# A change to a kernel

A Trainium2 kernel in Tile. Each change is traced through the code before it is run; then its result is given, and at the end why.

## The inputs

The reference program's inputs, by name, type and shape:

~~~text
L0_attn_hidden_states: float32 [2, 1024, 1024]
L0_attn_Wqkv: float32 [3072, 1024]
L0_attn_q_ln_w: float32 [1024]
L0_attn_q_ln_b: float32 [1024]
L0_attn_k_ln_w: float32 [1024]
L0_attn_k_ln_b: float32 [1024]
L0_attn_Wout: float32 [1024, 1024]
L0_ffn_weight_real: float32 [1024, 1024]
L0_ffn_bias: float32 [1024]
~~~

## The kernel

This version passes the check below.

~~~python
from contextlib import ExitStack
import concourse.bass as bass
import concourse.tile as tile
from concourse import mybir
from concourse.masks import make_identity
from concourse._compat import with_exitstack
FP = mybir.dt.float32
AF = mybir.ActivationFunctionType
ALU = mybir.AluOpType
AX = mybir.AxisListType
N_HEADS = 32
HEAD_DIM = 32
CLIP_QKV = 8.0
ALIBI_BIAS_MAX = 8.0
EPS = 1e-5
MASKED = -3.0e38
@with_exitstack
def parallel_block_kernel(
    ctx: ExitStack,
    tc: tile.TileContext,
    x: bass.AP,
    wqkv_t: bass.AP,
    q_w: bass.AP,
    q_b: bass.AP,
    k_w: bass.AP,
    k_b: bass.AP,
    wout_t: bass.AP,
    wffn_t: bass.AP,
    bias: bass.AP,
    out: bass.AP,
):
    nc = tc.nc
    B, S, D = x.shape
    P = 128
    NT = S // P
    NC = D // P
    HALF = 512
    NH2 = D // HALF
    HG = HALF // HEAD_DIM
    DT = 3
    QK_SCALE = HEAD_DIM ** (-0.5)
    slopes = [2.0 ** (-(h + 1) * ALIBI_BIAS_MAX / N_HEADS) for h in range(N_HEADS)]
    const = ctx.enter_context(tc.tile_pool(name="const", bufs=1))
    kv = ctx.enter_context(tc.tile_pool(name="kv", bufs=1))
    wpool = ctx.enter_context(tc.tile_pool(name="w", bufs=9))
    tok = ctx.enter_context(tc.tile_pool(name="tok", bufs=NT))
    resid = ctx.enter_context(tc.tile_pool(name="resid", bufs=NT))
    work = ctx.enter_context(tc.tile_pool(name="work", bufs=6))
    small = ctx.enter_context(tc.tile_pool(name="small", bufs=4))
    ps_mm = ctx.enter_context(tc.tile_pool(name="ps_mm", bufs=2, space=bass.MemoryType.PSUM))
    ps_tr = ctx.enter_context(tc.tile_pool(name="ps_tr", bufs=2, space=bass.MemoryType.PSUM))
    ps_o = ctx.enter_context(tc.tile_pool(name="ps_o", bufs=2, space=bass.MemoryType.PSUM))
    ident = const.tile([P, P], FP, tag="ident", name="ident")
    make_identity(nc, ident)
    mean_w = const.tile([P, P], FP, tag="mean_w", name="mean_w")
    nc.vector.memset(mean_w, 1.0 / D)
    eps_t = const.tile([P, 1], FP, tag="eps", name="eps_t")
    nc.vector.memset(eps_t, EPS)
    rel = const.tile([P, S], FP, tag="rel", name="rel")
    nc.gpsimd.iota(
        rel,
        pattern=[[1, S]],
        base=-(S - P),
        channel_multiplier=-1,
        allow_small_or_imprecise_dtypes=True,
    )
    nc.gpsimd.affine_select(
        out=rel,
        in_=rel,
        compare_op=ALU.is_ge,
        fill=MASKED,
        base=S - P,
        pattern=[[-1, S]],
        channel_multiplier=1,
    )
    lnp = const.tile([P, 4, NC], FP, tag="lnp", name="lnp")
    for j, src in enumerate((q_w, q_b, k_w, k_b)):
        nc.sync.dma_start(lnp[:, j, :], src)
    lnq = const.tile([P, 2, NC], FP, tag="lnq", name="lnq")
    nc.vector.tensor_scalar(lnq, lnp[:, 0:2, :], QK_SCALE, None, ALU.mult)
    def load_weights(src, e0, what):
        tiles = []
        for c in range(NC):
            w = wpool.tile([P, D], FP, tag="w", name=f"w_{what}_{c}")
            nc.sync.dma_start(w, src[c * P : (c + 1) * P, e0 : e0 + D])
            tiles.append(w)
        return tiles
    def project(lhs, w, what):
        ps = ps_mm.tile([P, D], FP, tag="mm", name=f"mm_{what}")
        for c in range(NC):
            for n in range(NH2):
                nc.tensor.matmul(
                    ps[:, n * HALF : (n + 1) * HALF],
                    lhs[:, c, :],
                    w[c][:, n * HALF : (n + 1) * HALF],
                    start=(c == 0),
                    stop=(c == NC - 1),
                )
        return ps
    def normalize(dst, src, what):
        stats = small.tile([P, NH2, 6], FP, tag="stats", name=f"stats_{what}")
        for n in range(NH2):
            nc.vector.bn_stats(stats[:, n, :], src[:, n * HALF : (n + 1) * HALF])
        mv = small.tile([P, 2], FP, tag="mv", name=f"mv_{what}")
        nc.vector.bn_aggr(mv, stats.rearrange("p n s -> p (n s)"))
        rstd = small.tile([P, 1], FP, tag="rstd", name=f"rstd_{what}")
        nc.scalar.activation(rstd, mv[:, 1:2], AF.Sqrt, bias=eps_t)
        nc.vector.reciprocal(rstd, rstd)
        nc.vector.tensor_scalar(dst, src, mv[:, 0:1], rstd, ALU.subtract, ALU.mult)
    def to_channels(src, put, what):
        for g in range(NC // 4):
            ps = ps_tr.tile([P, 4, P], FP, tag="tr", name=f"tr_{what}_{g}")
            for j in range(4):
                c = g * 4 + j
                nc.tensor.transpose(ps[:, j, :], src[:, c * P : (c + 1) * P], ident)
            put(g * 4, ps)
    for b in range(B):
        w_f = load_weights(wffn_t, 0, f"f{b}")
        bias_bc = work.tile([P, D], FP, tag="oT", name=f"bias_{b}", bufs=1)
        nc.gpsimd.dma_start(bias_bc, bias.partition_broadcast(P))
        xres = [
            resid.tile([P, D], FP, tag="resid", name=f"x_{b}_{t}") for t in range(NT)
        ]
        for t in range(NT):
            nc.gpsimd.dma_start(xres[t], x[b, t * P : (t + 1) * P, :])
        alpha = ps_mm.tile([P, D], FP, tag="mm", name=f"alpha_{b}")
        for c in range(NC):
            aw = work.tile([P, D], FP, tag="raw", name=f"absw_{b}_{c}")
            nc.scalar.activation(aw, w_f[c], AF.Abs)
            for n in range(NH2):
                nc.tensor.matmul(
                    alpha[:, n * HALF : (n + 1) * HALF],
                    mean_w,
                    aw[:, n * HALF : (n + 1) * HALF],
                    start=(c == 0),
                    stop=(c == NC - 1),
                )
        for c in range(NC):
            nc.scalar.activation(w_f[c], w_f[c], AF.Sign)
            nc.vector.tensor_tensor(w_f[c], w_f[c], alpha, ALU.mult)
        xnT = []
        def norm_tile(t):
            xn = work.tile([P, D], FP, tag="raw", name=f"xn_{b}_{t}")
            normalize(xn, xres[t], f"x{b}_{t}")
            xt = tok.tile([P, NC, P], FP, tag="tok", name=f"xnT_{b}_{t}")
            def put(c0, ps):
                if c0 == 0:
                    nc.scalar.copy(xt[:, c0 : c0 + 4, :], ps)
                else:
                    nc.vector.tensor_copy(xt[:, c0 : c0 + 4, :], ps)
            to_channels(xn, put, f"x{b}_{t}")
            xnT.append(xt)
            nc.gpsimd.tensor_tensor(xres[t], xres[t], bias_bc, ALU.add)
        norm_tile(0)
        for t in range(NT):
            if t + 1 < NT:
                norm_tile(t + 1)
            ps = project(xnT[t], w_f, f"f{b}_{t}")
            nc.vector.tensor_tensor(xres[t], xres[t], ps, ALU.add)
        kT = kv.tile([P, NC, S], FP, tag="kT", name=f"kT_{b}")
        v = kv.tile([P, NT, D], FP, tag="v", name=f"v_{b}")
        qT = []
        def qk_tokens(t, w, what):
            ps = project(xnT[t], w, f"{what}{b}_{t}")
            raw = work.tile([P, D], FP, tag="raw", name=f"{what}raw_{b}_{t}")
            nc.vector.tensor_scalar(raw, ps, -CLIP_QKV, CLIP_QKV, ALU.max, ALU.min)
            normalize(raw, raw, f"{what}{b}_{t}")
            return raw
        def k_channels(t, raw):
            def put(c0, ps):
                for j in range(4):
                    c = c0 + j
                    dst = kT[:, c, t * P : (t + 1) * P]
                    sc, bi = lnp[:, 2, c : c + 1], lnp[:, 3, c : c + 1]
                    affine(dst, ps[:, j, :], sc, bi, c0)
            to_channels(raw, put, f"k{b}_{t}")
        def q_channels(t, raw):
            qt = tok.tile([P, NC, P], FP, tag="tok", name=f"qT_{b}_{t}")
            qT.append(qt)
            def put(c0, ps):
                for j in range(4):
                    c = c0 + j
                    sc, bi = lnq[:, 0, c : c + 1], lnq[:, 1, c : c + 1]
                    affine(qt[:, c, :], ps[:, j, :], sc, bi, c0)
            to_channels(raw, put, f"q{b}_{t}")
        def affine(dst, src, sc, bi, c0):
            if c0 == 0:
                nc.scalar.activation(dst, src, AF.Identity, bias=bi, scale=sc)
            else:
                nc.vector.tensor_scalar(dst, src, sc, bi, ALU.mult, ALU.add)
        w_k = load_weights(wqkv_t, D, f"k{b}")
        w_v = load_weights(wqkv_t, 2 * D, f"v{b}")
        w_q = load_weights(wqkv_t, 0, f"q{b}")
        w_o = load_weights(wout_t, 0, f"o{b}")
        pending = None
        for t in range(NT):
            raw = qk_tokens(t, w_k, "k")
            if pending is not None:
                k_channels(*pending)
            pending = (t, raw)
        for t in range(NT):
            ps = project(xnT[t], w_v, f"v{b}_{t}")
            nc.vector.tensor_scalar(
                v[:, t, :], ps, -CLIP_QKV, CLIP_QKV, ALU.max, ALU.min
            )
            if pending is not None:
                k_channels(*pending)
                pending = None
        for t in range(NT):
            raw = qk_tokens(t, w_q, "q")
            if pending is not None:
                q_channels(*pending)
            pending = (t, raw)
        q_channels(*pending)
        state = {}
        def scores(i, h):
            c, r0 = h // 4, HEAD_DIM * (h % 4)
            L = (i + 1) * P
            ps = ps_mm.tile([P, S], FP, tag="mm", name=f"sc_{b}_{i}_{h}")
            for k0 in range(0, L, HALF):
                k1 = min(k0 + HALF, L)
                nc.tensor.matmul(
                    ps[:, k0:k1],
                    qT[i][r0 : r0 + HEAD_DIM, c, :],
                    kT[r0 : r0 + HEAD_DIM, c, k0:k1],
                    start=True,
                    stop=True,
                )
            pr = work.tile([P, S], FP, tag="raw", name=f"pr_{b}_{i}_{h}")
            nc.vector.scalar_tensor_tensor(
                pr[:, :L], rel[:, S - L :], slopes[h], ps[:, :L], ALU.mult, ALU.add
            )
            nmax = small.tile([P, 1], FP, tag="nmax", name=f"nmax_{b}_{i}_{h}")
            nc.vector.tensor_reduce(nmax, pr[:, :L], AX.X, ALU.max, negate=True)
            den = small.tile([P, 1], FP, tag="den", name=f"den_{b}_{i}_{h}")
            nc.scalar.activation(pr[:, :L], pr[:, :L], AF.Exp, bias=nmax, accum_out=den)
            state["pr", i, h] = pr, den
        def normalize_probs(i, h):
            pr, den = state["pr", i, h]
            L = (i + 1) * P
            rden = small.tile([P, 1], FP, tag="rden", name=f"rden_{b}_{i}_{h}")
            nc.vector.reciprocal(rden, den)
            nc.vector.tensor_scalar(pr[:, :L], pr[:, :L], rden, None, ALU.mult)
        def transpose_probs(i, h):
            pr, _ = state.pop(("pr", i, h))
            parts = []
            for g0 in range(0, i + 1, 4):
                n = min(4, i + 1 - g0)
                ps = ps_tr.tile([P, 4, P], FP, tag="tr", name=f"trp_{b}_{i}_{h}_{g0}")
                for j in range(n):
                    kc = g0 + j
                    nc.tensor.transpose(
                        ps[:, j, :], pr[:, kc * P : (kc + 1) * P], ident
                    )
                pT = work.tile([P, 4, P], FP, tag="pT", name=f"pT_{b}_{i}_{h}_{g0}", bufs=4)
                nc.scalar.copy(pT[:, :n, :], ps[:, :n, :])
                parts.append(pT)
            state["pT", i, h] = parts
        def weigh_values(i, h):
            hg, hh = h // HG, h % HG
            r0 = HEAD_DIM * (h % 4)
            parts = state.pop(("pT", i, h))
            if hh == 0:
                state["o", i, hg] = ps_o.tile(
                    [P, NC // NH2, P], FP, tag="o", name=f"o_{b}_{i}_{hg}"
                )
            po = state["o", i, hg]
            for kc in range(i + 1):
                nc.tensor.matmul(
                    po[r0 : r0 + HEAD_DIM, hh // 4, :],
                    v[:, kc, h * HEAD_DIM : (h + 1) * HEAD_DIM],
                    parts[kc // 4][:, kc % 4, :],
                    start=(kc == 0),
                    stop=(kc == i),
                )
            if hh == HG - 1:
                if hg == 0:
                    state["oT", i] = work.tile(
                        [P, NC, P], FP, tag="oT", name=f"oT_{b}_{i}", bufs=1
                    )
                g0 = hg * (NC // NH2)
                nc.vector.tensor_copy(
                    state["oT", i][:, g0 : g0 + NC // NH2, :],
                    state.pop(("o", i, hg)),
                )
        def finish(i, h):
            if h == N_HEADS - 1:
                ps = project(state.pop(("oT", i)), w_o, f"o{b}_{i}")
                nc.vector.tensor_tensor(xres[i], xres[i], ps, ALU.add)
                nc.gpsimd.dma_start(out[b, i * P : (i + 1) * P, :], xres[i])
        items = [(i, h) for i in range(NT) for h in range(N_HEADS)]
        stages = (
            (0, scores),
            (1, normalize_probs),
            (DT, transpose_probs),
            (DT + 1, weigh_values),
            (DT + 2, finish),
        )
        for n in range(len(items) + stages[-1][0]):
            for behind, stage in stages:
                if 0 <= n - behind < len(items):
                    stage(*items[n - behind])
_OUT = ((2, 1024, 1024), "float32")
def kernel(**inputs):
    import numpy as _np
    import concourse.bacc as _bacc
    import concourse.tile as _tile
    from concourse import mybir as _mybir
    from concourse.bass_utils import run_bass_kernel_spmd as _run
    def given(name):
        return _np.asarray(inputs[name])
    def columns(name):
        return _np.ascontiguousarray(given(name).reshape(-1, 128).T)
    def transposed(name):
        return _np.ascontiguousarray(given(name).T)
    laid = {
        "x": _np.ascontiguousarray(given("L0_attn_hidden_states")),
        "wqkv_t": transposed("L0_attn_Wqkv"),
        "q_w": columns("L0_attn_q_ln_w"),
        "q_b": columns("L0_attn_q_ln_b"),
        "k_w": columns("L0_attn_k_ln_w"),
        "k_b": columns("L0_attn_k_ln_b"),
        "wout_t": transposed("L0_attn_Wout"),
        "wffn_t": transposed("L0_ffn_weight_real"),
        "bias": _np.ascontiguousarray(given("L0_ffn_bias")),
    }
    nc = _bacc.Bacc("TRN2", target_bir_lowering=False, num_devices=1)
    arrays, args = {}, []
    for name, a in laid.items():
        arrays[f"in_{name}_dram"] = a
        args.append(
            nc.dram_tensor(
                f"in_{name}_dram", a.shape, _mybir.dt.from_np(a.dtype), kind="ExternalInput"
            ).ap()
        )
    shape, dtype = _OUT
    args.append(
        nc.dram_tensor(
            "out_dram", shape, _mybir.dt.from_np(_np.dtype(dtype)), kind="ExternalOutput"
        ).ap()
    )
    with _tile.TileContext(nc) as tc:
        parallel_block_kernel(tc, *args)
    r = _run(nc, [arrays], core_ids=[0])
    return r.results[0]["out_dram"]
~~~

## The check

Each version is built for the chip and then run in the instruction-level simulator with its race detector on. The run must end, and the outputs must be finite and agree with the reference within bounds. A version can fail by a data race, a semaphore race, a deadlock, NaN or inf, wrong values, a read of memory that it has not written, or a refusal by the build. The simulator fills memory that was never written with NaN and refuses most reads of bytes that still belong to an earlier tile. Tile gives a tile its slot at its first write; tiles of one tag take their slots in the order in which the code first writes them, while other ready work may be reordered; a deadlock over slots is found when the kernel is built. The race detector takes semaphore waits and drains, with what follows from them, as order. Queue order serves between TensorE's matmuls and transposes, except in the row-tile case below; on another engine it does not order a compute instruction's write after an earlier compute instruction's read, whatever the distance. It also counts as data races, when nothing orders them, two engines on one PSUM bank and 32-partition quadrant, reads included; two matmuls from different row tiles of one tiling mode into one bank and quadrant; and two Pool instructions in which different Q7 cores both read or both write the same 16 partitions, the cores being counted from each operand's start partition. A wait on an engine's compute instruction covers its earlier compute instructions. Most reads of SBUF or PSUM bytes last written under another tensor's name are refused, padding included.

## Change 1, to the kernel above

~~~diff
--- before.py
+++ after.py
@@ -5,6 +5,8 @@
 from concourse.masks import make_identity
 from concourse._compat import with_exitstack
 FP = mybir.dt.float32
+FR = mybir.dt.float32r
+BF = mybir.dt.bfloat16
 AF = mybir.ActivationFunctionType
 ALU = mybir.AluOpType
 AX = mybir.AxisListType
@@ -14,6 +16,7 @@
 ALIBI_BIAS_MAX = 8.0
 EPS = 1e-5
 MASKED = -3.0e38
+LOWEST = -3.4e38
 @with_exitstack
 def parallel_block_kernel(
     ctx: ExitStack,
@@ -36,270 +39,568 @@
     NC = D // P
     HALF = 512
     NH2 = D // HALF
-    HG = HALF // HEAD_DIM
-    DT = 3
+    G = 4
+    NQB = S // HALF
+    NQ = HALF // P
+    LEAD = 3
+    RING = 18
+    RATE_1, RATE_2 = 1.08, 0.75
     QK_SCALE = HEAD_DIM ** (-0.5)
     slopes = [2.0 ** (-(h + 1) * ALIBI_BIAS_MAX / N_HEADS) for h in range(N_HEADS)]
+    ctx.enter_context(tc.manual_schedule())
     const = ctx.enter_context(tc.tile_pool(name="const", bufs=1))
-    kv = ctx.enter_context(tc.tile_pool(name="kv", bufs=1))
-    wpool = ctx.enter_context(tc.tile_pool(name="w", bufs=9))
-    tok = ctx.enter_context(tc.tile_pool(name="tok", bufs=NT))
-    resid = ctx.enter_context(tc.tile_pool(name="resid", bufs=NT))
-    work = ctx.enter_context(tc.tile_pool(name="work", bufs=6))
+    big = ctx.enter_context(tc.tile_pool(name="big", bufs=1))
+    wpool = ctx.enter_context(tc.tile_pool(name="w", bufs=RING))
+    group = ctx.enter_context(tc.tile_pool(name="group", bufs=3))
+    work = ctx.enter_context(tc.tile_pool(name="work", bufs=2))
     small = ctx.enter_context(tc.tile_pool(name="small", bufs=4))
-    ps_mm = ctx.enter_context(tc.tile_pool(name="ps_mm", bufs=2, space=bass.MemoryType.PSUM))
-    ps_tr = ctx.enter_context(tc.tile_pool(name="ps_tr", bufs=2, space=bass.MemoryType.PSUM))
-    ps_o = ctx.enter_context(tc.tile_pool(name="ps_o", bufs=2, space=bass.MemoryType.PSUM))
+    dram = ctx.enter_context(tc.tile_pool(name="dram", bufs=2, space=bass.MemoryType.DRAM))
+    ps_s = ctx.enter_context(tc.tile_pool(name="ps_s", bufs=5, space=bass.MemoryType.PSUM))
+    ps_f = ctx.enter_context(tc.tile_pool(name="ps_f", bufs=2, space=bass.MemoryType.PSUM))
+    ps_o = ctx.enter_context(tc.tile_pool(name="ps_o", bufs=1, space=bass.MemoryType.PSUM))
     ident = const.tile([P, P], FP, tag="ident", name="ident")
     make_identity(nc, ident)
+    ident_b = const.tile([P, P], BF, tag="ident_b", name="ident_b")
+    nc.vector.tensor_copy(ident_b, ident)
+    ones_b = const.tile([P, P], BF, tag="ones_b", name="ones_b")
+    nc.vector.memset(ones_b, 1.0)
     mean_w = const.tile([P, P], FP, tag="mean_w", name="mean_w")
     nc.vector.memset(mean_w, 1.0 / D)
     eps_t = const.tile([P, 1], FP, tag="eps", name="eps_t")
     nc.vector.memset(eps_t, EPS)
+    NO = NT
     rel = const.tile([P, S], FP, tag="rel", name="rel")
-    nc.gpsimd.iota(
-        rel,
-        pattern=[[1, S]],
-        base=-(S - P),
-        channel_multiplier=-1,
-        allow_small_or_imprecise_dtypes=True,
-    )
-    nc.gpsimd.affine_select(
-        out=rel,
-        in_=rel,
-        compare_op=ALU.is_ge,
-        fill=MASKED,
-        base=S - P,
-        pattern=[[-1, S]],
-        channel_multiplier=1,
-    )
+    behind = const.tile([P, P], FP, tag="behind", name="behind")
+    pos = const.tile([P, G, NT], FP, tag="pos", name="pos")
+    off = const.tile([P, NO], FP, tag="off", name="off")
+    kpos = const.tile([P, N_HEADS, NO], FP, tag="kpos", name="kpos")
+    steep = const.tile([P, N_HEADS, 1], FP, tag="steep", name="steep")
+    inv_q = const.tile([P, NC], FP, tag="inv_q", name="inv_q")
     lnp = const.tile([P, 4, NC], FP, tag="lnp", name="lnp")
-    for j, src in enumerate((q_w, q_b, k_w, k_b)):
-        nc.sync.dma_start(lnp[:, j, :], src)
     lnq = const.tile([P, 2, NC], FP, tag="lnq", name="lnq")
-    nc.vector.tensor_scalar(lnq, lnp[:, 0:2, :], QK_SCALE, None, ALU.mult)
-    def load_weights(src, e0, what):
-        tiles = []
+    alpha = const.tile([P, D], FP, tag="alpha", name="alpha")
+    shift_b = const.tile([P, NT, P], BF, tag="shift", name="shift_b")
+    bias_bc = const.tile([P, D], FP, tag="bias_bc", name="bias_bc")
+    def constants():
+        nc.gpsimd.iota(
+            rel,
+            pattern=[[1, S]],
+            base=-(S - P),
+            channel_multiplier=-1,
+            allow_small_or_imprecise_dtypes=True,
+        )
+        nc.gpsimd.affine_select(
+            out=rel,
+            in_=rel,
+            compare_op=ALU.is_ge,
+            fill=MASKED,
+            base=S - P,
+            pattern=[[-1, S]],
+            channel_multiplier=1,
+        )
+        nc.vector.memset(behind, 0.0)
+        nc.gpsimd.affine_select(
+            out=behind,
+            in_=behind,
+            compare_op=ALU.is_ge,
+            fill=MASKED,
+            base=0,
+            pattern=[[1, P]],
+            channel_multiplier=-1,
+        )
+        nc.gpsimd.iota(
+            pos,
+            pattern=[[0, G * NQB], [P, NT // NQB]],
+            base=-(HALF // 2),
+            channel_multiplier=1,
+            allow_small_or_imprecise_dtypes=True,
+        )
+        nc.gpsimd.iota(
+            off,
+            pattern=[[P, NO]],
+            base=-(NT - NT // NQB) * P - HALF // 2,
+            channel_multiplier=1,
+            allow_small_or_imprecise_dtypes=True,
+        )
+        for h in range(N_HEADS):
+            nc.gpsimd.tensor_scalar(kpos[:, h, :], off, slopes[h], None, ALU.mult)
+            nc.vector.memset(steep[:, h, :], 1.0 / slopes[h])
+            r0 = HEAD_DIM * (h % G)
+            nc.vector.memset(
+                inv_q[r0 : r0 + HEAD_DIM, h // G : h // G + 1], QK_SCALE / slopes[h]
+            )
+        for j, src in enumerate((q_w, q_b, k_w, k_b)):
+            nc.sync.dma_start(lnp[:, j, :], src)
+        for j in range(2):
+            nc.vector.tensor_tensor(lnq[:, j, :], lnp[:, j, :], inv_q, ALU.mult)
+        nc.gpsimd.memset(shift_b, 0.0)
+        nc.gpsimd.dma_start(bias_bc, bias.partition_broadcast(P))
+    stream = []
+    for b in range(B):
+        for what, e0 in (("k", D), ("q", 0), ("v", 2 * D)):
+            stream.append((f"{what}{b}", wqkv_t, e0))
+    stream.append(("f", wffn_t, 0))
+    stream.append(("o", wout_t, 0))
+    W = {}
+    to_load = [
+        (what, src, e0, n, c)
+        for what, src, e0 in stream
+        for n in range(NH2)
+        for c in range(NC)
+    ]
+    def load_weights(count):
+        for _ in range(min(count, len(to_load))):
+            what, src, e0, n, c = to_load.pop(0)
+            w = wpool.tile([P, HALF], FP, tag="w", name=f"w_{what}_{n}_{c}")
+            nc.sync.dma_start(
+                w, src[c * P : (c + 1) * P, e0 + n * HALF : e0 + (n + 1) * HALF]
+            )
+            W[what, n, c] = w
+    done = set()
+    sides = []
+    def advance_sides():
+        for s in list(sides):
+            if next(s, None) is None:
+                sides.remove(s)
+    def io_tile(name):
+        return work.tile([P, D], FP, tag="io", name=name, bufs=5)
+    def raw_tile(name):
+        return work.tile([P, D], FP, tag="raw", name=name, bufs=3)
+    def fill_tile(name):
+        return ps_f.tile([P, HALF], FP, tag="f", name=name)
+    def tokens(t):
+        return slice(t * P, (t + 1) * P)
+    def half(n):
+        return slice(n * HALF, (n + 1) * HALF)
+    kd, qd, vd, od, xd, part = ({} for _ in range(6))
+    for b in range(B):
+        for what, d in (("k", kd), ("q", qd), ("o", od), ("x", xd)):
+            d[b] = dram.tile([NC, P, S], FP, tag=f"{what}d", name=f"{what}d_{b}")
+        vd[b] = dram.tile([S, D], FP, tag="vd", name=f"vd_{b}")
+        part[b] = dram.tile([S, D], FP, tag="part", name=f"part_{b}")
+    def products(ps, lhs, what, n, last):
         for c in range(NC):
-            w = wpool.tile([P, D], FP, tag="w", name=f"w_{what}_{c}")
-            nc.sync.dma_start(w, src[c * P : (c + 1) * P, e0 : e0 + D])
-            tiles.append(w)
-        return tiles
-    def project(lhs, w, what):
-        ps = ps_mm.tile([P, D], FP, tag="mm", name=f"mm_{what}")
-        for c in range(NC):
-            for n in range(NH2):
-                nc.tensor.matmul(
-                    ps[:, n * HALF : (n + 1) * HALF],
-                    lhs[:, c, :],
-                    w[c][:, n * HALF : (n + 1) * HALF],
-                    start=(c == 0),
-                    stop=(c == NC - 1),
-                )
-        return ps
-    def normalize(dst, src, what):
+            nc.tensor.matmul(
+                ps, lhs[:, c, :], W[what, n, c], start=(c == 0), stop=(c == NC - 1)
+            )
+            if last:
+                load_weights(1)
+            if c % 2 == 1 and c < NC - 1:
+                yield True
+    def stats_of(src, what):
         stats = small.tile([P, NH2, 6], FP, tag="stats", name=f"stats_{what}")
         for n in range(NH2):
-            nc.vector.bn_stats(stats[:, n, :], src[:, n * HALF : (n + 1) * HALF])
+            nc.vector.bn_stats(stats[:, n, :], src[:, half(n)])
+        return stats
+    def spread(stats, what):
         mv = small.tile([P, 2], FP, tag="mv", name=f"mv_{what}")
         nc.vector.bn_aggr(mv, stats.rearrange("p n s -> p (n s)"))
         rstd = small.tile([P, 1], FP, tag="rstd", name=f"rstd_{what}")
-        nc.scalar.activation(rstd, mv[:, 1:2], AF.Sqrt, bias=eps_t)
-        nc.vector.reciprocal(rstd, rstd)
-        nc.vector.tensor_scalar(dst, src, mv[:, 0:1], rstd, ALU.subtract, ALU.mult)
-    def to_channels(src, put, what):
-        for g in range(NC // 4):
-            ps = ps_tr.tile([P, 4, P], FP, tag="tr", name=f"tr_{what}_{g}")
-            for j in range(4):
-                c = g * 4 + j
-                nc.tensor.transpose(ps[:, j, :], src[:, c * P : (c + 1) * P], ident)
-            put(g * 4, ps)
-    for b in range(B):
-        w_f = load_weights(wffn_t, 0, f"f{b}")
-        bias_bc = work.tile([P, D], FP, tag="oT", name=f"bias_{b}", bufs=1)
-        nc.gpsimd.dma_start(bias_bc, bias.partition_broadcast(P))
-        xres = [
-            resid.tile([P, D], FP, tag="resid", name=f"x_{b}_{t}") for t in range(NT)
-        ]
+        nc.scalar.activation(rstd, mv[:, 1:2], AF.Ln, bias=eps_t)
+        nc.scalar.activation(rstd, rstd, AF.Exp, scale=-0.5)
+        return mv, rstd
+    def transposed(src, c0, what):
+        ps = ps_f.tile([P, 4, P], FP, tag="f", name=f"tr_{what}_{c0}")
+        for j in range(4):
+            nc.tensor.transpose(
+                ps[:, j, :], src[:, (c0 + j) * P : (c0 + j + 1) * P], ident
+            )
+        return ps
+    xT = {}
+    xin = {}
+    def load_x(b, t):
+        xin[b, t] = io_tile(f"x_{b}_{t}")
+        nc.sync.dma_start(xin[b, t], x[b, tokens(t), :])
+    def layernorm(b, t):
+        what = f"x{b}_{t}"
+        if t == 0:
+            xT[b] = big.tile([P, NC, S], FP, tag="big", name=f"xT_{b}")
+        src = xin.pop((b, t))
+        stats = stats_of(src, what)
+        mv, rstd = spread(stats, what)
+        yield True
+        xn = raw_tile(f"xn_{b}_{t}")
+        nc.vector.tensor_scalar(
+            xn, src, mv[:, 0:1], rstd, ALU.subtract, ALU.mult
+        )
+        yield True
+        for c0 in range(0, NC, 4):
+            ps = transposed(xn, c0, what)
+            dst = xT[b][:, c0 : c0 + 4, tokens(t)]
+            if c0 == 0:
+                nc.scalar.copy(dst, ps)
+            else:
+                nc.vector.tensor_copy(dst, ps)
+            if c0 == 0:
+                yield True
+        nc.gpsimd.dma_start(
+            xd[b][:, :, tokens(t)].rearrange("c p s -> p c s"), xT[b][:, :, tokens(t)]
+        )
+    def clip(dst, ps):
+        nc.vector.tensor_scalar(dst, ps, -CLIP_QKV, CLIP_QKV, ALU.max, ALU.min)
+    def to_channels(what, b, t, raw, par, at, d):
+        name = f"{what}{b}_{t}"
+        stats = stats_of(raw, name)
+        mv, rstd = spread(stats, name)
+        yield True
+        yield True
+        nc.vector.tensor_scalar(raw, raw, mv[:, 0:1], rstd, ALU.subtract, ALU.mult)
+        yield True
+        dst = work.tile([P, NC, P], FP, tag="io", name=f"{what}T_{b}_{t}", bufs=5)
+        for c0 in range(0, NC, 4):
+            tr = transposed(raw, c0, name)
+            for c in range(c0, c0 + 4):
+                sc, bi = par[:, at, c : c + 1], par[:, at + 1, c : c + 1]
+                if c0 == 0:
+                    nc.scalar.activation(
+                        dst[:, c, :], tr[:, c - c0, :], AF.Identity, bias=bi, scale=sc
+                    )
+                else:
+                    nc.vector.tensor_scalar(
+                        dst[:, c, :], tr[:, c - c0, :], sc, bi, ALU.mult, ALU.add
+                    )
+            if c0 == 0:
+                yield True
+        nc.gpsimd.dma_start(d[b][:, :, tokens(t)].rearrange("c p s -> p c s"), dst)
+        if t == NT - 1:
+            done.add((what, b))
+    def keys_or_queries(what, b):
+        par, at, d = (lnp, 2, kd) if what == "k" else (lnq, 0, qd)
+        if what == "k":
+            load_x(b, 0)
+            if b == 0:
+                load_weights(RING)
+            load_x(b, 1)
+            for _ in layernorm(b, 0):
+                yield True
         for t in range(NT):
-            nc.gpsimd.dma_start(xres[t], x[b, t * P : (t + 1) * P, :])
-        alpha = ps_mm.tile([P, D], FP, tag="mm", name=f"alpha_{b}")
-        for c in range(NC):
-            aw = work.tile([P, D], FP, tag="raw", name=f"absw_{b}_{c}")
-            nc.scalar.activation(aw, w_f[c], AF.Abs)
+            if what == "k" and t + 1 < NT:
+                sides.append(layernorm(b, t + 1))
+                if t + 2 < NT:
+                    load_x(b, t + 2)
+            raw = raw_tile(f"{what}raw_{b}_{t}")
+            lhs = xT[b][:, :, tokens(t)]
             for n in range(NH2):
+                ps = fill_tile(f"mm_{what}{b}_{t}_{n}")
+                yield from products(ps, lhs, f"{what}{b}", n, t == NT - 1)
+                clip(raw[:, half(n)], ps)
+                yield True
+            sides.append(to_channels(what, b, t, raw, par, at, d))
+    def values(b):
+        for t in range(NT):
+            dst = io_tile(f"v_{b}_{t}")
+            for n in range(NH2):
+                ps = fill_tile(f"mm_v{b}_{t}_{n}")
+                yield from products(
+                    ps, xT[b][:, :, tokens(t)], f"v{b}", n, t == NT - 1
+                )
+                clip(dst[:, half(n)], ps)
+                yield True
+            nc.gpsimd.dma_start(vd[b][tokens(t), :], dst)
+        done.add(("v", b))
+    def binary_linear():
+        sg = big.tile([P, NC, D], FR, tag="big", name="sg")
+        for n in range(NH2):
+            ps = fill_tile(f"ps_a_{n}")
+            for c in range(NC):
+                w = W["f", n, c]
+                aw = raw_tile(f"absw_{n}_{c}")
+                nc.vector.scalar_tensor_tensor(
+                    aw[:, :HALF], w, -1.0, w, ALU.mult, ALU.max
+                )
+                nc.scalar.activation(sg[:, c, half(n)], w, AF.Sign)
+                load_weights(1)
                 nc.tensor.matmul(
-                    alpha[:, n * HALF : (n + 1) * HALF],
-                    mean_w,
-                    aw[:, n * HALF : (n + 1) * HALF],
-                    start=(c == 0),
-                    stop=(c == NC - 1),
+                    ps, mean_w, aw[:, :HALF], start=(c == 0), stop=(c == NC - 1)
                 )
-        for c in range(NC):
-            nc.scalar.activation(w_f[c], w_f[c], AF.Sign)
-            nc.vector.tensor_tensor(w_f[c], w_f[c], alpha, ALU.mult)
-        xnT = []
-        def norm_tile(t):
-            xn = work.tile([P, D], FP, tag="raw", name=f"xn_{b}_{t}")
-            normalize(xn, xres[t], f"x{b}_{t}")
-            xt = tok.tile([P, NC, P], FP, tag="tok", name=f"xnT_{b}_{t}")
-            def put(c0, ps):
-                if c0 == 0:
-                    nc.scalar.copy(xt[:, c0 : c0 + 4, :], ps)
-                else:
-                    nc.vector.tensor_copy(xt[:, c0 : c0 + 4, :], ps)
-            to_channels(xn, put, f"x{b}_{t}")
-            xnT.append(xt)
-            nc.gpsimd.tensor_tensor(xres[t], xres[t], bias_bc, ALU.add)
-        norm_tile(0)
+                yield True
+            nc.vector.tensor_copy(alpha[:, half(n)], ps)
+        every = [(b, t) for b in range(B) for t in range(NT)]
+        ready = {}
+        def prepare(b, t):
+            xt = work.tile([P, NC, P], FP, tag="io", name=f"xt_{b}_{t}", bufs=5)
+            nc.sync.dma_start(xt, xd[b][:, :, tokens(t)].rearrange("c p s -> p c s"))
+            xr = io_tile(f"xr_{b}_{t}")
+            nc.sync.dma_start(xr, x[b, tokens(t), :])
+            yield True
+            nc.gpsimd.tensor_tensor(xr, xr, bias_bc, ALU.add)
+            hl = []
+            for c0 in range(0, NC, 4):
+                two = work.tile(
+                    [P, 2, 4, P], FR, tag="hl", name=f"hl_{b}_{t}_{c0}", bufs=3
+                )
+                high, low = two[:, 0, :, :], two[:, 1, :, :]
+                whole = xt[:, c0 : c0 + 4, :]
+                nc.vector.tensor_copy(high, whole)
+                nc.vector.tensor_tensor(low, whole, high.bitcast(FP), ALU.subtract)
+                hl.append(two)
+                ready[b, t] = xr, hl
+                yield True
+        for _ in prepare(*every[0]):
+            pass
+        for a, (b, t) in enumerate(every):
+            xr, hl = ready.pop((b, t))
+            if a + 1 < len(every):
+                sides.append(prepare(*every[a + 1]))
+            fo = raw_tile(f"fo_{b}_{t}")
+            for n in range(NH2):
+                ps = fill_tile(f"mm_f{b}_{t}_{n}")
+                for m in range(2 * NC):
+                    c = m // 2
+                    nc.tensor.matmul(
+                        ps,
+                        hl[c // 4][:, m % 2, c % 4, :],
+                        sg[:, c, half(n)],
+                        start=(m == 0),
+                        stop=(m == 2 * NC - 1),
+                    )
+                    if m == 7:
+                        yield True
+                nc.vector.tensor_tensor(
+                    fo[:, half(n)], ps, alpha[:, half(n)], ALU.mult
+                )
+                yield True
+            nc.gpsimd.tensor_tensor(xr, xr, fo, ALU.add)
+            nc.gpsimd.dma_start(part[b][tokens(t), :], xr)
+    def output(b):
+        ot, xr = {}, {}
+        def load(t):
+            ot[t] = work.tile([P, NC, P], FP, tag="io", name=f"ot_{b}_{t}", bufs=5)
+            nc.sync.dma_start(ot[t], od[b][:, :, tokens(t)].rearrange("c p s -> p c s"))
+            xr[t] = io_tile(f"po_{b}_{t}")
+            nc.sync.dma_start(xr[t], part[b][tokens(t), :])
+        load(0)
         for t in range(NT):
             if t + 1 < NT:
-                norm_tile(t + 1)
-            ps = project(xnT[t], w_f, f"f{b}_{t}")
-            nc.vector.tensor_tensor(xres[t], xres[t], ps, ALU.add)
-        kT = kv.tile([P, NC, S], FP, tag="kT", name=f"kT_{b}")
-        v = kv.tile([P, NT, D], FP, tag="v", name=f"v_{b}")
-        qT = []
-        def qk_tokens(t, w, what):
-            ps = project(xnT[t], w, f"{what}{b}_{t}")
-            raw = work.tile([P, D], FP, tag="raw", name=f"{what}raw_{b}_{t}")
-            nc.vector.tensor_scalar(raw, ps, -CLIP_QKV, CLIP_QKV, ALU.max, ALU.min)
-            normalize(raw, raw, f"{what}{b}_{t}")
-            return raw
-        def k_channels(t, raw):
-            def put(c0, ps):
-                for j in range(4):
-                    c = c0 + j
-                    dst = kT[:, c, t * P : (t + 1) * P]
-                    sc, bi = lnp[:, 2, c : c + 1], lnp[:, 3, c : c + 1]
-                    affine(dst, ps[:, j, :], sc, bi, c0)
-            to_channels(raw, put, f"k{b}_{t}")
-        def q_channels(t, raw):
-            qt = tok.tile([P, NC, P], FP, tag="tok", name=f"qT_{b}_{t}")
-            qT.append(qt)
-            def put(c0, ps):
-                for j in range(4):
-                    c = c0 + j
-                    sc, bi = lnq[:, 0, c : c + 1], lnq[:, 1, c : c + 1]
-                    affine(qt[:, c, :], ps[:, j, :], sc, bi, c0)
-            to_channels(raw, put, f"q{b}_{t}")
-        def affine(dst, src, sc, bi, c0):
-            if c0 == 0:
-                nc.scalar.activation(dst, src, AF.Identity, bias=bi, scale=sc)
-            else:
-                nc.vector.tensor_scalar(dst, src, sc, bi, ALU.mult, ALU.add)
-        w_k = load_weights(wqkv_t, D, f"k{b}")
-        w_v = load_weights(wqkv_t, 2 * D, f"v{b}")
-        w_q = load_weights(wqkv_t, 0, f"q{b}")
-        w_o = load_weights(wout_t, 0, f"o{b}")
-        pending = None
-        for t in range(NT):
-            raw = qk_tokens(t, w_k, "k")
-            if pending is not None:
-                k_channels(*pending)
-            pending = (t, raw)
-        for t in range(NT):
-            ps = project(xnT[t], w_v, f"v{b}_{t}")
-            nc.vector.tensor_scalar(
-                v[:, t, :], ps, -CLIP_QKV, CLIP_QKV, ALU.max, ALU.min
-            )
-            if pending is not None:
-                k_channels(*pending)
-                pending = None
-        for t in range(NT):
-            raw = qk_tokens(t, w_q, "q")
-            if pending is not None:
-                q_channels(*pending)
-            pending = (t, raw)
-        q_channels(*pending)
-        state = {}
-        def scores(i, h):
-            c, r0 = h // 4, HEAD_DIM * (h % 4)
-            L = (i + 1) * P
-            ps = ps_mm.tile([P, S], FP, tag="mm", name=f"sc_{b}_{i}_{h}")
-            for k0 in range(0, L, HALF):
-                k1 = min(k0 + HALF, L)
-                nc.tensor.matmul(
-                    ps[:, k0:k1],
-                    qT[i][r0 : r0 + HEAD_DIM, c, :],
-                    kT[r0 : r0 + HEAD_DIM, c, k0:k1],
-                    start=True,
-                    stop=True,
+                load(t + 1)
+            for n in range(NH2):
+                ps = fill_tile(f"mm_o{b}_{t}_{n}")
+                yield from products(ps, ot[t], "o", n, False)
+                dst = xr[t][:, half(n)]
+                nc.vector.tensor_tensor(dst, dst, ps, ALU.add)
+                yield True
+            nc.gpsimd.dma_start(out[b, tokens(t), :], xr[t])
+    def before_attention():
+        for b in range(B):
+            yield from keys_or_queries("k", b)
+            yield from keys_or_queries("q", b)
+            yield from values(b)
+        done.add("projected")
+        yield from binary_linear()
+        done.add("binary")
+    pieces = {"now": before_attention(), "due": 0.0}
+    def fill(count):
+        pieces["due"] += count
+        while pieces["due"] >= 1.0:
+            pieces["due"] -= 1.0
+            if pieces["now"] is not None and next(pieces["now"], None) is None:
+                pieces["now"] = None
+            advance_sides()
+    def fill_until(what):
+        while what not in done:
+            fill(1)
+    st = {}
+    def load_keys(b, g):
+        for what, d in (("k", kd), ("q", qd)):
+            tile_ = group.tile([P, S], FP, tag=what, name=f"{what}g_{b}_{g}")
+            nc.sync.dma_start(tile_, d[b][g])
+            st[what, b, g] = tile_
+    def load_values(b, g):
+        v = group.tile([P, NT, P], FP, tag="v", name=f"vg_{b}_{g}", bufs=2)
+        nc.sync.dma_start(
+            v, vd[b].rearrange("(t p) d -> p t d", p=P)[:, :, g * P : (g + 1) * P]
+        )
+        st["v", b, g] = v
+    def open_group(b, g):
+        for what in ("mx", "nm", "den"):
+            st[what, b, g] = small.tile(
+                [P, G, NT], FP, tag=what, name=f"{what}_{b}_{g}", bufs=2
+            )
+    def first_scores(b, g, i, k0):
+        L = (i + 1) * P
+        n = min(HALF, L - k0)
+        q, k = st["q", b, g], st["k", b, g]
+        for j in range(G):
+            r = slice(32 * j, 32 * j + 32)
+            ps = ps_s.tile([P, HALF], FP, tag="s", name=f"s1_{b}_{g}_{i}_{k0}_{j}")
+            nc.tensor.matmul(
+                ps[:, :n], q[r, tokens(i)], k[r, k0 : k0 + n], start=True, stop=True
+            )
+            st["s1", j] = ps
+        for j in range(G):
+            ps = st.pop(("s1", j))
+            if k0 == 0:
+                st["pr", b, g, i, j] = work.tile(
+                    [P, S], FP, tag="pr", name=f"pr_{b}_{g}_{i}_{j}", bufs=5
                 )
-            pr = work.tile([P, S], FP, tag="raw", name=f"pr_{b}_{i}_{h}")
-            nc.vector.scalar_tensor_tensor(
-                pr[:, :L], rel[:, S - L :], slopes[h], ps[:, :L], ALU.mult, ALU.add
-            )
-            nmax = small.tile([P, 1], FP, tag="nmax", name=f"nmax_{b}_{i}_{h}")
-            nc.vector.tensor_reduce(nmax, pr[:, :L], AX.X, ALU.max, negate=True)
-            den = small.tile([P, 1], FP, tag="den", name=f"den_{b}_{i}_{h}")
-            nc.scalar.activation(pr[:, :L], pr[:, :L], AF.Exp, bias=nmax, accum_out=den)
-            state["pr", i, h] = pr, den
-        def normalize_probs(i, h):
-            pr, den = state["pr", i, h]
-            L = (i + 1) * P
-            rden = small.tile([P, 1], FP, tag="rden", name=f"rden_{b}_{i}_{h}")
-            nc.vector.reciprocal(rden, den)
-            nc.vector.tensor_scalar(pr[:, :L], pr[:, :L], rden, None, ALU.mult)
-        def transpose_probs(i, h):
-            pr, _ = state.pop(("pr", i, h))
-            parts = []
-            for g0 in range(0, i + 1, 4):
-                n = min(4, i + 1 - g0)
-                ps = ps_tr.tile([P, 4, P], FP, tag="tr", name=f"trp_{b}_{i}_{h}_{g0}")
-                for j in range(n):
-                    kc = g0 + j
-                    nc.tensor.transpose(
-                        ps[:, j, :], pr[:, kc * P : (kc + 1) * P], ident
-                    )
-                pT = work.tile([P, 4, P], FP, tag="pT", name=f"pT_{b}_{i}_{h}_{g0}", bufs=4)
-                nc.scalar.copy(pT[:, :n, :], ps[:, :n, :])
-                parts.append(pT)
-            state["pT", i, h] = parts
-        def weigh_values(i, h):
-            hg, hh = h // HG, h % HG
-            r0 = HEAD_DIM * (h % 4)
-            parts = state.pop(("pT", i, h))
-            if hh == 0:
-                state["o", i, hg] = ps_o.tile(
-                    [P, NC // NH2, P], FP, tag="o", name=f"o_{b}_{i}_{hg}"
+            pr = st["pr", b, g, i, j]
+            o0 = S - L + k0
+            m = st["mx", b, g][:, j, i : i + 1]
+            nc.vector.tensor_tensor_reduce(
+                out=pr[:, k0 : k0 + n],
+                in0=ps[:, :n],
+                in1=rel[:, o0 : o0 + n],
+                scale=slopes[g * G + j],
+                scalar=LOWEST if k0 == 0 else m,
+                op0=ALU.add,
+                op1=ALU.max,
+                accum_out=m,
+            )
+        if k0 + n < L:
+            return None
+        nm = st["nm", b, g]
+        nc.vector.tensor_scalar(nm[:, :, i], st["mx", b, g][:, :, i], -1.0, None, ALU.mult)
+        def sums():
+            for j in range(G):
+                pr = st.pop(("pr", b, g, i, j))
+                nc.scalar.activation(
+                    pr[:, :L],
+                    pr[:, :L],
+                    AF.Exp,
+                    bias=nm[:, j, i : i + 1],
+                    accum_out=st["den", b, g][:, j, i : i + 1],
                 )
-            po = state["o", i, hg]
-            for kc in range(i + 1):
-                nc.tensor.matmul(
-                    po[r0 : r0 + HEAD_DIM, hh // 4, :],
-                    v[:, kc, h * HEAD_DIM : (h + 1) * HEAD_DIM],
-                    parts[kc // 4][:, kc % 4, :],
-                    start=(kc == 0),
-                    stop=(kc == i),
-                )
-            if hh == HG - 1:
-                if hg == 0:
-                    state["oT", i] = work.tile(
-                        [P, NC, P], FP, tag="oT", name=f"oT_{b}_{i}", bufs=1
-                    )
-                g0 = hg * (NC // NH2)
-                nc.vector.tensor_copy(
-                    state["oT", i][:, g0 : g0 + NC // NH2, :],
-                    state.pop(("o", i, hg)),
-                )
-        def finish(i, h):
-            if h == N_HEADS - 1:
-                ps = project(state.pop(("oT", i)), w_o, f"o{b}_{i}")
-                nc.vector.tensor_tensor(xres[i], xres[i], ps, ALU.add)
-                nc.gpsimd.dma_start(out[b, i * P : (i + 1) * P, :], xres[i])
-        items = [(i, h) for i in range(NT) for h in range(N_HEADS)]
-        stages = (
-            (0, scores),
-            (1, normalize_probs),
-            (DT, transpose_probs),
-            (DT + 1, weigh_values),
-            (DT + 2, finish),
-        )
-        for n in range(len(items) + stages[-1][0]):
-            for behind, stage in stages:
-                if 0 <= n - behind < len(items):
-                    stage(*items[n - behind])
+        return sums
+    def shifts(b, g):
+        nm, den = st.pop(("nm", b, g)), st.pop(("den", b, g))
+        st.pop(("mx", b, g))
+        nc.scalar.activation(den, den, AF.Ln)
+        yield True
+        sh = small.tile([P, G, NT], FP, tag="sh", name=f"sh_{b}_{g}", bufs=2)
+        nc.vector.tensor_tensor(sh, nm, den, ALU.subtract)
+        nc.vector.tensor_tensor(sh, sh, steep[:, g * G : (g + 1) * G, :].to_broadcast([P, G, NT]), ALU.mult)
+        nc.vector.tensor_tensor(sh, sh, pos, ALU.subtract)
+        sb = shift_b.rearrange("p i (j r) -> p j i r", j=G)
+        for n in range(3):
+            nc.vector.tensor_copy(sb[:, :, :, n], sh)
+            if n < 2:
+                nc.vector.tensor_tensor(sh, sh, sb[:, :, :, n], ALU.subtract)
+        yield True
+        ps = ps_f.tile([P, NT, P], BF, tag="f", name=f"trs_{b}_{g}")
+        for i in range(NT):
+            nc.tensor.transpose(ps[:, i, :], shift_b[:, i, :], ident_b)
+        rows = small.tile([P, S], BF, tag="rows", name=f"rows_{b}_{g}", bufs=2)
+        nc.vector.tensor_copy(rows, ps.rearrange("p i q -> p (i q)"))
+        st["rows", b, g] = rows
+    def second_scores(b, g, qb, kt):
+        q0 = max(kt * P, qb * HALF)
+        n = (qb + 1) * HALF - q0
+        q, k, rows = st["q", b, g], st["k", b, g], st["rows", b, g]
+        banks = [
+            ps_s.tile([P, HALF], FP, tag="s", name=f"s2_{b}_{g}_{qb}_{kt}_{j}")
+            for j in range(G)
+        ]
+        for j in range(G):
+            r = slice(32 * j, 32 * j + 32)
+            nc.tensor.matmul(
+                banks[j][:, :n], k[r, tokens(kt)], q[r, q0 : q0 + n], start=True, stop=False
+            )
+        for j in range(G):
+            r = slice(32 * j, 32 * j + 3)
+            nc.tensor.matmul(
+                banks[j][:, :n], ones_b[r, :], rows[r, q0 : q0 + n], start=False, stop=True
+            )
+        a = kt - qb * NQ + NT - NQ
+        for j in range(G):
+            if q0 == kt * P:
+                nc.vector.tensor_tensor(banks[j][:, :P], banks[j][:, :P], behind, ALU.add)
+        for j in range(G):
+            h = g * G + j
+            pT = work.tile(
+                [P, HALF], FP, tag="pT", name=f"pT_{b}_{g}_{qb}_{kt}_{j}", bufs=8
+            )
+            nc.scalar.activation(
+                pT[:, :n],
+                banks[j][:, :n],
+                AF.Exp,
+                bias=kpos[:, h, a : a + 1],
+                scale=slopes[h],
+            )
+            st["pT", j] = pT
+    def weigh_values(b, g, qb, kt):
+        q0 = max(kt * P, qb * HALF)
+        n = (qb + 1) * HALF - q0
+        last = (qb + 1) * NQ - 1
+        if kt == 0:
+            st["o"] = ps_o.tile([P, HALF], FP, tag="o", name=f"o_{b}_{g}_{qb}")
+        po = st["o"]
+        v = st["v", b, g]
+        for j in range(G):
+            nc.tensor.matmul(
+                po[32 * j : 32 * j + 32, HALF - n :],
+                v[:, kt, 32 * j : 32 * j + 32],
+                st.pop(("pT", j))[:, :n],
+                start=(kt == 0),
+                stop=(kt == last),
+            )
+        if kt == last:
+            ot = work.tile([P, HALF], FP, tag="ot", name=f"o_{b}_{g}_{qb}")
+            nc.vector.tensor_copy(ot, st.pop("o"))
+            nc.gpsimd.dma_start(od[b][g][:, half(qb)], ot)
+            if (g, qb) == (NC - 1, NQB - 1):
+                done.add(("o", b))
+    first, second = [], []
+    groups = [(b, g) for b in range(B) for g in range(NC)]
+    for b, g in groups:
+        for i in range(NT):
+            for k0 in range(0, (i + 1) * P, HALF):
+                first.append((b, g, i, k0))
+        for qb in range(NQB):
+            for kt in range((qb + 1) * NQ):
+                second.append((b, g, qb, kt))
+    per = len(first) // len(groups)
+    lead = per + LEAD
+    steps = len(first) + lead + 1
+    fill(6)
+    constants()
+    fill_until(("q", 0))
+    load_keys(0, 0)
+    fill(20)
+    sums, chains = None, []
+    turn = B * per * NC // B + lead
+    for n in range(steps):
+        u, m = n // per, n - lead
+        if n % per == per - 4 and u + 1 < len(groups):
+            if groups[u + 1][1] == 0:
+                fill_until(("q", groups[u + 1][0]))
+            load_keys(*groups[u + 1])
+        if n % per == 1 and 0 < u <= len(groups):
+            fill_until(("v", groups[u - 1][0]))
+            load_values(*groups[u - 1])
+        if n == turn + 2:
+            rest = pieces["now"]
+            def after(rest=rest):
+                if rest is not None:
+                    yield from rest
+                yield from output(0)
+                done.add("output")
+            pieces["now"] = after()
+        rate = RATE_1 if n < turn else RATE_2
+        if n < len(first):
+            if n % per == 0:
+                open_group(*groups[u])
+            held = first_scores(*first[n])
+            if sums is not None:
+                sums()
+            sums = held
+        elif sums is not None:
+            sums()
+            sums = None
+        for c in list(chains):
+            if next(c, None) is None:
+                chains.remove(c)
+        if n % per == 0 and 0 < u <= len(groups):
+            chains.append(shifts(*groups[u - 1]))
+            next(chains[-1])
+        fill(rate)
+        if 0 <= m - 1 < len(second):
+            weigh_values(*second[m - 1])
+        if 0 <= m < len(second):
+            second_scores(*second[m])
+        fill(rate)
+    fill_until("output")
+    for _ in output(1):
+        advance_sides()
 _OUT = ((2, 1024, 1024), "float32")
 def kernel(**inputs):
     import numpy as _np
~~~

### Trace

1. Hunks in order.
   - Constants: `FR`, `BF`, `LOWEST` are added.
   - Pools: `big`(1), `w`(18), `group`(3), `work`, `small`, DRAM pool; PSUM `ps_s`(5), `ps_f`(2), `ps_o`(1); `manual_schedule()`.
   - Setup: `constants()` fills `rel`, `behind`, `pos`, `off`, `kpos`, `steep`, `inv_q`, `lnp`, `lnq`, `shift_b`, `bias_bc`.
   - Weights: a ring of half-width tiles from `to_load`.
   - Projections: generators `keys_or_queries`, `values`, `binary_linear`, `output`, with `sides`; results go through DRAM tiles.
   - Attention: `first_scores`, `shifts`, `second_scores`, `weigh_values`, and a driver of 208 steps.

2. PSUM: 5+2+1 = 8 banks. `trs` is [128,8,128] bf16 = 2048 bytes, one bank.

3. SBUF bytes per partition.
   - const: 512+256+256+512+32+4096+512+128+32+1024+128+32+128+64+4096+2048+4096 = 17952.
   - big 32768; w 18·2048 = 36864; group k,q 24576 and v 8192.
   - work: io 20480, raw 12288, hl 12288, pr 20480, pT 16384, ot 4096.
   - small: 256+128+128+768+256+4096 = 5632.
   - The sum is 212000. The Trainium skill puts 224 KiB less 16 KiB of scratch at about 208 KiB. It fits by about 800; the old kernel needed 211040.

4. Weight ring. Stream k0,q0,v0,k1,q1,v1,f,o has 16 tiles each, 128 in all. `load_weights(RING)` issues 18. Each `load_weights(1)` follows the last matmul on one tile (`t == NT - 1`), so load 18 takes tile 0's slot after its last reader. After v1, 18+96 = 114 are issued, leaving 14; `binary_linear` asks 16 times, after both readers of `w`, and `min` caps it. The o tiles all land before `output`.

5. `big` has one slot. xT_1 is first written in `layernorm(1,0)`, after every v0 matmul and the `xd` store; `sg` follows the v1 matmuls. No later reader of the old tile remains.

6. `raw`, 3 slots. A token has 8 yields. `to_channels(t-1)` ends at advance 5, `layernorm(t+1)` at 4, and kraw_t is first clipped in the fourth `next`. Live then: kraw_{t-1}, xn_{t+1}, kraw_t, exactly 3. Layernorm ends at advance 4, before products of t+1 read xT. `io` holds at most 4 of 5.

7. `hl`, 3 slots. For item a the yields fall after n=0 m=7, n=0 end, n=1 m=7, n=1 end. `prepare(a+1)` writes its first hl tile at advance 2 (third slot) and its second at advance 3. The slot needed then is hl[a][0], whose last reader is n=1 m=7, already emitted. It fits with nothing to spare.

8. `ps_f`, 2 slots: a filling matmul bank stays open over yields, while each side's transpose is emptied in the same advance. One spare bank is always available.

9. `pr`, 5 slots: can this deadlock? At n=0, four pr tiles are written. At n=1 `first_scores` writes pr_1_0 in slot 5; pr_1_1 needs pr_0_0's slot, whose last reader is the Exp in `sums()`, called after `held = first_scores(...)`. In source order eight tiles are live. By engine: VectorE waits at pr_1_1 for ScalarE's Exp; that Exp needs pr_0_0 and `nm` of i=0, both earlier on VectorE, and a free ScalarE. No ScalarE instruction lies between that depends on the blocked reduces. So per-engine order has no cycle; each Exp frees one slot and VectorE proceeds. For i≥4, (5,0) before `sums` of i=4 has the same shape. Only a scheduler holding every engine to one global order would stick. How `manual_schedule` orders engines is not printed.

10. Driver, per = 12, lead = 15. Keys of u+1 load at n=12u+8; group u-2's last `second_scores` is at n=12u+2, so three slots serve. Values of u-1 load at 12u+1, first used at 12u+4; two slots serve. `shifts(u-1)` runs at 12u (Ln, after the last `sums()`), 12u+1 and 12u+2; `rows` is first read at 12u+3. `st.pop` of den comes after `sums()` used it. At the end m reaches 192, so second[191] is weighed.

11. Names and DRAM reads. `fill_until(("q", 0))` precedes `load_keys(0, 0)`, `fill_until(("v", ...))` precedes `load_values`. The last od_0 write is at n=turn, `output(0)` starts no earlier than turn+2, and `yield from rest` puts all `part` writes first. `constants()` comes after six pieces; `lnq` and the k rows of `lnp` are first read later, in `to_channels`. The PSUM tile and `ot` share the name `o_{b}_{g}_{qb}`; they lie in different pools and memories, and no printed line makes that a refusal.

12. PSUM rules. In `first_scores` and `second_scores` row tile j has its own tile. The K=3 matmul starts at partition 32j, the same row tile as its partner, and accumulates with `start=False` on the same columns. A reused bank was emptied by VectorE or ScalarE first. `weigh_values` uses column tiles in separate quadrants with K=128; kt=0 covers 512 columns. The Trainium skill has the first flag clear bits per bank and quadrant, so the four groups do not disturb each other.

13. Arithmetic. q carries QK_SCALE/slope; (ps+rel)·slope gives the old logits. rel at column S-L+k is k-q. `off[a]`, a = kt-4qb+4 in 0..7, is k-512qb-256; `pos` is q-512qb-256; the difference is k-q. `sh` = (-max-ln den)/slope - q in three bf16 parts keeps about 24 bits. The masked -3e38 is finite, its scaled Exp is 0. rstd as exp(-0.5·ln(var+eps)) is equal. High/low FR with exact signs, alpha applied after the sum, preserves the linear layer.

14. Legality. Each VectorE op has at most one PSUM tensor input; Pool touches only SBUF; FR operands are written as FR. `accum_out=m` with `scalar=m` is a pointer read of the same column, carrying the maximum over k0.

15. Forecast: pass. The riskiest new access is the write of pr_1_1 into a slot still awaiting its Exp; it closes through `nm` and the earlier reduces preceding it on VectorE. Should the builder allot slots in strict global order, the failure would be a deadlock at build. Next come the spare bytes, about 800.

Verdict before the run: it passes the check (chance of passing: 70 in 100).

### Result

The version passed the check.

## Why change 1 passed

A near version deadlocked:

~~~text
DeadlockException: Deadlock detected!
Tile tr_x1_4_4_2715 (needed by I-2716, InstMatmult from kernel.py::208) is waiting for a slot of tag 'f' of pool 'ps_f' (bufs=2); all of that tag's slots are held by mm_k1_3_0_2593, tr_k1_2_0_2709.
If the tiles on a line above must be live at the same time, raise bufs= for their tag or give some of them another tag.
  line 642, in kernel: with _tile.TileContext(nc) as tc:
~~~

From that version to this one (the hunks that bear on the fault; 8 others are left out):

~~~diff
--- before.py
+++ after.py
@@ -189,5 +186,5 @@
             if last:
                 load_weights(1)
-            if c % 2 == 1:
+            if c % 2 == 1 and c < NC - 1:
                 yield True
     def stats_of(src, what):
@@ -230,5 +227,4 @@
         for c0 in range(0, NC, 4):
             ps = transposed(xn, c0, what)
-            yield True
             dst = xT[b][:, c0 : c0 + 4, tokens(t)]
             if c0 == 0:
@@ -236,4 +232,6 @@
             else:
                 nc.vector.tensor_copy(dst, ps)
+            if c0 == 0:
+                yield True
         nc.gpsimd.dma_start(
             xd[b][:, :, tokens(t)].rearrange("c p s -> p c s"), xT[b][:, :, tokens(t)]
@@ -241,7 +239,6 @@
     def clip(dst, ps):
         nc.vector.tensor_scalar(dst, ps, -CLIP_QKV, CLIP_QKV, ALU.max, ALU.min)
-    def to_channels(what, b, t, raw, ps, par, at, d):
+    def to_channels(what, b, t, raw, par, at, d):
         name = f"{what}{b}_{t}"
-        clip(raw[:, half(1)], ps)
         stats = stats_of(raw, name)
         mv, rstd = spread(stats, name)
@@ -253,5 +250,4 @@
         for c0 in range(0, NC, 4):
             tr = transposed(raw, c0, name)
-            yield True
             for c in range(c0, c0 + 4):
                 sc, bi = par[:, at, c : c + 1], par[:, at + 1, c : c + 1]
@@ -264,4 +260,6 @@
                         dst[:, c, :], tr[:, c - c0, :], sc, bi, ALU.mult, ALU.add
                     )
+            if c0 == 0:
+                yield True
         nc.gpsimd.dma_start(d[b][:, :, tokens(t)].rearrange("c p s -> p c s"), dst)
         if t == NT - 1:
@@ -286,7 +284,7 @@
                 ps = fill_tile(f"mm_{what}{b}_{t}_{n}")
                 yield from products(ps, lhs, f"{what}{b}", n, t == NT - 1)
-                if n == 0:
-                    clip(raw[:, half(0)], ps)
-            sides.append(to_channels(what, b, t, raw, ps, par, at, d))
+                clip(raw[:, half(n)], ps)
+                yield True
+            sides.append(to_channels(what, b, t, raw, par, at, d))
     def values(b):
         for t in range(NT):
~~~

The place that the message names is `ps_f` with `bufs=2`. A projection bank (`mm_k…`) stays open over the yields inside `products`, while two side generators, `to_channels` and `layernorm`, each want a bank for transposes. That leaves one bank for both. It suffices because each side now takes its bank, emits every reader and only then yields: in both loops the copies or affines follow `transposed(...)` directly, and `if c0 == 0:` / `yield True` comes after them. `clip(raw[:, half(n)], ps)` likewise precedes its `yield True`, since `products` no longer yields after its last product.

The near version yielded straight after `tr = transposed(raw, c0, name)` and after `ps = transposed(xn, c0, what)`, before any reader. Its message shows this: `mm_k1_3_0_2593` and `tr_k1_2_0_2709` hold both slots, and `tr_x1_4_4_2715` waits for a third. The reader that would free `tr_k1_2_0` comes only on a later advance, behind the transpose that waits. It also passed a finished, unclipped `ps` into `to_channels`. The rule, shown by the message and the pool line: tiles of one tag that must be live at the same time must not exceed `bufs`. Which of the moved yields alone would suffice was not run.

On a chip. No chip run of this version is shown, and a pass in the simulator leaves that open.

The trace in hindsight. The forecast was right. Step 8 decided it: the open matmul bank plus a transpose "emptied in the same advance" is the arrangement the near version lacked, though step 15 ranked the `pr` slots as riskier. Recounts agree: 212000 bytes, about 800 spare, 8 yields per token, ends at advances 5 and 4, 114 loads issued, 208 driver steps. One false detail, in step 13: "/slope - q" should be minus `pos`, which is q-512qb-256, as the same step's earlier figures have it. The pass settles, for this build, the `pr` order of step 9, the space sum and the shared name `o_{b}_{g}_{qb}` of step 11. Step 9 left the ordering under `manual_schedule` open, as its code is not printed.

To carry over. When generators interleaved by yields share a small PSUM tag, count the tiles still unread at every yield, including the open accumulation, against `bufs`. Check that each side emits its tile's readers before it yields.
